# A change to a kernel

A Trainium2 kernel in Tile for eight cores. Each change is traced through the code before it is run; then its result is given, and at the end why.

## The inputs

From the reference program:

~~~python
kernel_name = 'mk_xattn_ffn_d1_seqx_r8_0a059a'
~~~

The reference program's inputs, by name, type and shape, before any split over the cores:

~~~text
x: bfloat16 [4, 256, 256]
ctx_1024: bfloat16 [4, 256, 128]
L0_xattn_in_proj_w: bfloat16 [256, 128]
L0_xattn_conv_w: bfloat16 [256, 4]
L0_xattn_conv_b: bfloat16 [256]
L0_xattn_x_proj_w: bfloat16 [40, 256]
L0_xattn_dt_proj_w: bfloat16 [256, 8]
L0_xattn_dt_proj_b: bfloat16 [256]
L0_xattn_A_log: bfloat16 [256, 16]
L0_xattn_D: bfloat16 [256]
L0_ffn_Wg: bfloat16 [256, 8]
L0_ffn_w1: bfloat16 [8, 256, 1024]
L0_ffn_w2: bfloat16 [8, 1024, 256]
~~~

## The kernel

This version passes the check below. Lines that stand in the diff are not repeated here, as marked.

~~~python
from concourse import mybir
import concourse.bass as bass
ALU = mybir.AluOpType
ACT = mybir.ActivationFunctionType
ENG = mybir.EngineType
BF = mybir.dt.bfloat16
F32 = mybir.dt.float32
RG = [list(range(8))]
AX = mybir.AxisListType.X
def input_shard_spec():
    batch = ("core_a", "core_b")
    return {
        "x": (batch, None, None),
        "ctx_1024": (batch, None, None),
        "L0_xattn_dt_proj_w": ("hbm", None),
        "L0_xattn_dt_proj_b": ("hbm",),
        "L0_xattn_A_log": ("hbm", None),
        "L0_xattn_D": ("hbm",),
        "L0_ffn_w1": (("core_a", "core_b", "hbm"), None, None),
# ... lines 20 to 39 stand in the diff
    ones = sb.tile([128, 256], BF, name="ones")
    V.memset(ones[:], 1.0)
    P.affine_select(out=ident[:], in_=ones[:, 0:128], compare_op=ALU.is_equal, fill=0.0, base=0, pattern=[[-1, 128]], channel_multiplier=1)
    ctx_sb = sb.tile([128, 2, 128], BF, name="ctx_sb")
    nc.sync.dma_start(out=ctx_sb[:], in_=ctx[0].rearrange("(t p) d -> p t d", p=128))
    ip = sb.tile([128, 2, 128], BF, name="ip")
# ... lines 46 to 164 stand in the diff
    pbc = ps.tile([128, 2, 256], F32, name="pbc", tag="bc", bufs=3)
    for j in range(2):
        for t in range(2):
            T.matmul(pbc[:, j, :], xpr[:, t, j].rearrange("p a n -> p (a n)"), u[:, t, :], start=(t == 0), stop=(t == 1))
    dtbf = sb.tile([128, 1], F32, name="dtbf")
    V.tensor_copy(dtbf[:], dtb[:])
    vb = sb.tile([128, 256], F32, name="vb")
    dl = sb.tile([128, 256], BF, name="dl")
# ... lines 173 to 325 stand in the diff
        for b in range(4):
# ... lines 327 to 341 stand in the diff
        cum = sb.tile([128, 4 * NCH], F32, name="cum")
        V.tensor_tensor_scan(cum[:], onesf[:], mflat, 0.0, ALU.mult, ALU.add)
        mb = sb.tile([128, 4 * NCH], BF, name="mb")
        V.tensor_copy(mb[:], mflat)
        cb2 = sb.tile([128, 4 * NCH], BF, name="cb2")
        V.tensor_tensor(cb2[:], cum[:], mflat, op=ALU.subtract)
        pp = ps.tile([128, 4 * NCH], F32, name="pp", tag="y", bufs=1)
# ... lines 349 to 397 stand in the diff
    def block(i):
# ... lines 399 to 406 stand in the diff
            S.activation(dst, src, ACT.Copy, scale=gf[:, b, c:c + 1])
        else:
            V.tensor_scalar(dst, src, gf[:, b, c:c + 1], None, op0=ALU.mult)
    def total(i):
        c, bs = pieces[i]
        n = 32 * len(bs)
        pf = ps.tile([128, n], F32, name="pf", tag="y", bufs=1)
# ... lines 414 to 428 stand in the diff
    down(1, 0, po)
    capacity()
    for b in range(4):
        gate(0, b, ct[0][:, b, :], "V")
    send(0)
    down(1, 1, po)
    gate(1, 0, po[:, 0, :], "V")
    gate(1, 1, po[:, 1, :], "A")
    send(1)
    po = ps.tile([128, 2, 256], F32, name="po", tag="out", bufs=2)
    down(1, 2, po)
    total(0)
    down(1, 3, po)
    gate(1, 2, po[:, 0, :], "V")
    gate(1, 3, po[:, 1, :], "A")
    send(2)
    total(1)
    total(2)
~~~

## The check

Each version is built for the chip and then run in the instruction-level simulator with its race detector on. The run must end, and the outputs must be finite and agree with the reference within bounds. A version can fail by a data race, a semaphore race, a deadlock, NaN or inf, wrong values, a read of memory that it has not written, or a refusal by the build. The simulator fills memory that was never written with NaN and refuses most reads of bytes that still belong to an earlier tile. Tile gives a tile its slot at its first write; tiles of one tag take their slots in the order in which the code first writes them, while other ready work may be reordered; a deadlock over slots is found when the kernel is built.

## Change 1, to the kernel above

~~~diff
--- before.py
+++ after.py
@@ -20,20 +20,22 @@
         "L0_ffn_w2": (("core_a", "core_b", "hbm"), None, None),
     }
 NCH = 2
-LC = 256 // NCH
 CAP = 320.0
 EPS = 1e-5
+CHUNKS = [(0, 64, 8), (64, 64, 8), (128, 128, 4)]
+GROUPS = [(0, 0), (0, 8), (1, 0), (1, 8), (2, 0), (2, 4), (2, 8), (2, 12)]
 def kernel(tc, ins, outs):
     nc = tc.nc
     with tc.sbuf_pool(name="sb", bufs=1) as sb, tc.sbuf_pool(name="wk", bufs=2) as wk, tc.psum_pool(name="ps", bufs=1) as ps:
-        every = [sb.tile([128, 8, LC], BF, name=f"every{c}") for c in range(NCH)]
+        ev01 = sb.tile([128, 2, 8, 64], BF, name="ev01")
+        ev2 = sb.tile([128, 8, 128], BF, name="ev2")
         widths = [128, 64, 64]
         red = [sb.tile([128, 8, n], BF, name=f"red{i}") for i, n in enumerate(widths)]
         fin = [sb.tile([128, 8, n], BF, name=f"fin{i}") for i, n in enumerate(widths)]
-        with tc.collective(replica_groups=RG, shared_outs=[t[:] for t in every + red + fin], sems=NCH + 6) as cc:
+        with tc.collective(replica_groups=RG, shared_outs=[t[:] for t in [ev01, ev2] + red + fin], sems=9) as cc:
             with tc.manual_schedule(engines={ENG.PE, ENG.DVE, ENG.Activation, ENG.Pool, ENG.SP}):
-                body(tc, nc, ins, outs[0], sb, wk, ps, cc, every, red, fin)
-def body(tc, nc, ins, out, sb, wk, ps, cc, every, red, fin):
+                body(tc, nc, ins, outs[0], sb, wk, ps, cc, ev01, ev2, red, fin)
+def body(tc, nc, ins, out, sb, wk, ps, cc, ev01, ev2, red, fin):
     x, ctx = ins["x"], ins["ctx_1024"]
     V, S, T, P = nc.vector, nc.scalar, nc.tensor, nc.gpsimd
     ident = sb.tile([128, 128], BF, name="ident")
@@ -46,119 +48,132 @@
     nc.scalar.dma_start(out=ip[:], in_=ins["L0_xattn_in_proj_w"].rearrange("(t p) d -> p t d", p=128))
     cw = sb.tile([128, 2, 4], BF, name="cw")
     nc.scalar.dma_start(out=cw[:], in_=ins["L0_xattn_conv_w"].rearrange("(t p) k -> p t k", p=128))
-    hs_ = nc.sync.partition_id() % 2
-    xr = sb.tile([128, 256], BF, name="xr")
-    nc.sync.dma_start(out=xr[:], in_=x[0, bass.ds(hs_ * 128, 128), :])
+    al = sb.tile([128, 16], BF, name="al")
+    nc.sync.dma_start(out=al[:], in_=ins["L0_xattn_A_log"][:, :])
+    xf = sb.tile([128, 2, 256], BF, name="xf")
+    nc.sync.dma_start(out=xf[:], in_=x[0].rearrange("(t p) d -> p t d", p=128))
     xp = sb.tile([40, 256], BF, name="xp")
-    nc.scalar.dma_start(out=xp[:], in_=ins["L0_xattn_x_proj_w"][:, :])
+    nc.sync.dma_start(out=xp[:], in_=ins["L0_xattn_x_proj_w"][:, :])
     cb = sb.tile([128, 2], BF, name="cb")
     nc.sync.dma_start(out=cb[:], in_=ins["L0_xattn_conv_b"].rearrange("(t p) -> p t", p=128))
     dtw = sb.tile([128, 8], BF, name="dtw")
-    nc.scalar.dma_start(out=dtw[:], in_=ins["L0_xattn_dt_proj_w"][:, :])
+    nc.sync.dma_start(out=dtw[:], in_=ins["L0_xattn_dt_proj_w"][:, :])
     dtb = sb.tile([128, 1], BF, name="dtb")
     nc.sync.dma_start(out=dtb[:], in_=ins["L0_xattn_dt_proj_b"].rearrange("(p o) -> p o", o=1))
-    al = sb.tile([16, 128], BF, name="al")
-    nc.sync.dma_start(out=al[:], in_=ins["L0_xattn_A_log"].rearrange("(t a) n -> t (a n)", t=16))
+    w1 = sb.tile([128, 2, 1024], BF, name="w1")
+    nc.sync.dma_start(out=w1[:], in_=ins["L0_ffn_w1"][0].rearrange("(t p) f -> p t f", p=128))
     dv = sb.tile([128, 1], BF, name="dv")
     nc.sync.dma_start(out=dv[:], in_=ins["L0_xattn_D"].rearrange("(p o) -> p o", o=1))
-    xc = sb.tile([128, 2, 128], BF, name="xc")
-    nc.sync.dma_start(out=xc[:], in_=x[0].rearrange("(t p) d -> p t d", p=128)[:, :, bass.ds(hs_ * 128, 128)])
     wg = sb.tile([128, 2, 8], BF, name="wg")
     nc.sync.dma_start(out=wg[:], in_=ins["L0_ffn_Wg"].rearrange("(t p) k -> p t k", p=128))
-    w1 = sb.tile([128, 2, 1024], BF, name="w1")
-    nc.sync.dma_start(out=w1[:], in_=ins["L0_ffn_w1"][0].rearrange("(t p) f -> p t f", p=128))
     w2 = sb.tile([128, 8, 256], BF, name="w2")
     nc.sync.dma_start(out=w2[:], in_=ins["L0_ffn_w2"][0].rearrange("(t p) d -> p t d", p=128))
+    S.preload_act_table_set("natural_log_exp_and_others")
+    an = sb.tile([128, 16], BF, name="an")
+    S.activation(an[:], al[:], ACT.Exp)
     S.preload_act_table_set("silu_and_others")
     wps = ps.tile([128, 256], F32, name="wps", tag="y", bufs=1)
     def keep_busy(n):
         for _ in range(n):
             T.matmul(wps[:], ones[:, 0:128], ones[:], start=True, stop=True)
     pidt = nc.tensor.partition_id()
-    keep_busy(8)
-    sel = sb.tile([128, 2048], BF, name="sel")
+    keep_busy(4)
+    pid = nc.vector.partition_id()
+    cwf = sb.tile([128, 8], F32, name="cwf")
+    dg = sb.tile([128, 8, 128], BF, name="dg")
+    cen = sb.tile([128, 128], BF, name="cen")
+    V.memset(cen[:], 1.0 / 256)
+    ncen = sb.tile([128, 128], BF, name="ncen")
+    V.memset(ncen[:], -1.0 / 256)
+    xin = sb.tile([128, 2, 4 + 256], BF, name="xin")
+    V.memset(xin[:, :, 0:4], 0.0)
+    wgx = sb.tile([128, 2, 9], BF, name="wgx")
+    V.memset(wgx[:], 1.0 / 256)
+    epsc = sb.tile([128, 2], F32, name="epsc")
+    V.memset(epsc[:, 0:1], EPS)
+    V.memset(epsc[:, 1:2], -0.5)
+    onesf = sb.tile([128, 4 * NCH], F32, name="onesf")
+    V.memset(onesf[:], 1.0)
     zb = sb.tile([128, 248], BF, name="zb")
     P.memset(zb[:], 1.0)
     P.affine_select(out=zb[:], in_=zb[:], compare_op=ALU.is_ge, fill=0.0, base=1920, pattern=[[-16, 248]], channel_multiplier=1)
     P.affine_select(out=zb[:], in_=zb[:], compare_op=ALU.is_ge, fill=0.0, base=15 - 1920, pattern=[[16, 248]], channel_multiplier=-1)
     ust = sb.tile([128, 128], BF, name="ust")
     P.affine_select(out=ust[:], in_=ones[:, 0:128], compare_op=ALU.is_gt, fill=0.0, base=0, pattern=[[1, 128]], channel_multiplier=-1)
-    pid = nc.vector.partition_id()
-    cen = sb.tile([128, 128], BF, name="cen")
-    V.memset(cen[:], 1.0 / 256)
-    ncen = sb.tile([128, 128], BF, name="ncen")
-    V.memset(ncen[:], -1.0 / 256)
-    cT = sb.tile([128, 256], BF, name="cT")
-    xin = sb.tile([128, 2, 4 + 256], BF, name="xin")
-    V.memset(xin[:, :, 0:4], 0.0)
-    wgx = sb.tile([128, 2, 9], BF, name="wgx")
-    V.memset(wgx[:], 1.0 / 256)
-    onesf = sb.tile([128, 4 * NCH], F32, name="onesf")
-    V.memset(onesf[:], 1.0)
-    epsc = sb.tile([128, 1], F32, name="epsc")
-    V.memset(epsc[:], EPS)
-    W = LC + 2
-    dA = [sb.tile([128, 16, W], F32, name=f"dA{c}") for c in range(NCH)]
-    db = [sb.tile([128, 16, W], F32, name=f"db{c}") for c in range(NCH)]
-    hh = [sb.tile([128, 16, W], BF, name=f"hh{c}") for c in range(NCH)]
-    V.tensor_copy(sel[:].rearrange("p (e n) -> p e n", n=16), ident[:].unsqueeze(2).broadcast_to([128, 128, 16]))
+    dA, db, hh = [], [], []
+    for s, (_, w, _) in enumerate(CHUNKS):
+        dA.append(sb.tile([128, 16, w + 2], F32, name=f"dA{s}"))
+        db.append(sb.tile([128, 16, w + 2], BF, name=f"db{s}"))
+        hh.append(sb.tile([128, 16, w + 2], BF, name=f"hh{s}"))
+        P.memset(dA[s][:, :, 0:2], 0.0)
+        P.memset(db[s][:, :, 0:2], 0.0)
+    sel = sb.tile([128, 128, 16], BF, name="sel")
+    selA = sb.tile([128, 128, 16], BF, name="selA")
+    idw = ident[:].unsqueeze(2).broadcast_to([128, 128, 16])
     idc = sb.tile([128, 128], BF, name="idc")
     V.tensor_tensor(idc[:], ident[:], cen[:], op=ALU.subtract)
     pt = ps.tile([128, 256], BF, name="pt", tag="pre", bufs=2)
     for t in range(2):
         T.transpose(pt[:, t * 128:(t + 1) * 128], ctx_sb[:, t, :], ident[:])
-    keep_busy(1)
+    cT = sb.tile([128, 256], BF, name="cT")
     V.tensor_copy(cT[:], pt[:])
     pip = ps.tile([128, 256], BF, name="pip", tag="pre", bufs=2)
     for t in range(2):
         T.transpose(pip[:, t * 128:(t + 1) * 128], ip[:, t, :], ident[:])
+    V.tensor_copy(cwf[:], cw[:].rearrange("p t k -> p (t k)"))
     ipT = sb.tile([128, 256], BF, name="ipT")
     V.tensor_copy(ipT[:], pip[:])
-    cwf = sb.tile([128, 8], F32, name="cwf")
-    V.tensor_copy(cwf[:], cw[:].rearrange("p t k -> p (t k)"))
-    dg = sb.tile([128, 8, 128], BF, name="dg")
-    keep_busy(2)
+    keep_busy(1)
     pxi = [ps.tile([128, 256], F32, name=f"pxi{t}", tag="bc", bufs=3) for t in range(2)]
     for t in range(2):
         T.matmul(pxi[t][:], ipT[:, t * 128:(t + 1) * 128], cT[:], start=True, stop=True)
-    px = ps.tile([128, 2, 40], BF, name="px", tag="pre", bufs=2)
-    for t in range(2):
-        T.transpose(px[:, t, :], xp[:, t * 128:(t + 1) * 128], ident[0:40, 0:40])
     for i in range(4):
         V.tensor_scalar(dg[:, i, :], ident[:], cwf[:, i:i + 1], None, op0=ALU.mult)
+    S.copy(xin[:, 1, 4:], pxi[1][:])
+    V.tensor_copy(xin[:, 0, 4:], pxi[0][:])
     for i in range(4, 8):
-        P.tensor_scalar(dg[:, i, :], ident[:], cwf[:, i:i + 1], None, op0=ALU.mult)
-    for c in range(NCH):
-        P.memset(dA[c][:, :, 0:2], 0.0)
-        P.memset(db[c][:, :, 0:2], 0.0)
-    S.copy(xin[:, 0, 4:], pxi[0][:])
-    S.copy(xin[:, 1, 4:], pxi[1][:])
+        V.tensor_scalar(dg[:, i, :], ident[:], cwf[:, i:i + 1], None, op0=ALU.mult)
+    px = ps.tile([128, 2, 40], BF, name="px", tag="pre", bufs=2)
+    for t in range(2):
+        T.transpose(px[:, t, :], xp[:, t * 128:(t + 1) * 128], ident[0:40, 0:40])
     pd = ps.tile([8, 128], BF, name="pd", tag="pre", bufs=2)
     T.transpose(pd[:], dtw[:], ident[:])
-    xpr = sb.tile([128, 2, 2, 8, 16], BF, name="xpr")
+    xr = sb.tile([128, 256], BF, name="xr")
+    V.tensor_copy(xr[:].unsqueeze(1), xf[:, bass.ds(pid % 2, 1), :])
+    st = sb.tile([128, 6], F32, name="st")
+    V.bn_stats(st[:], xr[:])
+    mv = sb.tile([128, 2], F32, name="mv")
+    V.bn_aggr(mv[:], st[:])
+    zr = sb.tile([128, 1], F32, name="zr")
+    zm = sb.tile([128, 1], F32, name="zm")
+    P.tensor_tensor(zr[:], mv[:, 1:2], epsc[:, 0:1], op=ALU.add)
+    P.tensor_tensor(zr[:], zr[:], epsc[:, 1:2], op=ALU.pow)
     dtT = sb.tile([8, 128], BF, name="dtT")
     V.tensor_copy(dtT[:], pd[:])
-    for t in range(2):
-        V.tensor_copy(xpr[:, t], px[:, t, 8:40].rearrange("p (j n) -> p j n", j=2).unsqueeze(2).broadcast_to([128, 2, 8, 16]))
     pu = [ps.tile([128, 256], F32, name=f"pu{t}", tag="out", bufs=2) for t in range(2)]
     u = sb.tile([128, 2, 256], BF, name="u")
     wdt = sb.tile([128, 2, 128], BF, name="wdt")
+    sz = sb.tile([128, 256], F32, name="sz")
+    xpr = sb.tile([128, 2, 2, 8, 16], BF, name="xpr")
+    pdt = ps.tile([128, 2, 128], F32, name="pdt", tag="bc", bufs=3)
     for t in range(2):
         for k in range(4):
             T.matmul(pu[t][:], dg[:, t * 4 + k, :], xin[:, t, k + 1:k + 257], start=(k == 0), stop=(k == 3))
         S.activation(u[:, t, :], pu[t][:], ACT.Silu, bias=cb[:, t:t + 1])
         if t == 0:
-            pdt = ps.tile([128, 2, 128], F32, name="pdt", tag="bc", bufs=3)
             for t_ in range(2):
                 T.matmul(pdt[:, t_, :], xp[0:8, t_ * 128:(t_ + 1) * 128], dtT[:], start=True, stop=True)
-            V.tensor_copy(wdt[:], pdt[:])
+    V.scalar_tensor_tensor(zm[:], mv[:, 0:1], -1.0, zr[:], op0=ALU.mult, op1=ALU.mult)
+    for t in range(2):
+        V.tensor_copy(xpr[:, t], px[:, t, 8:40].rearrange("p (j n) -> p j n", j=2).unsqueeze(2).broadcast_to([128, 2, 8, 16]))
+    V.tensor_copy(wdt[:], pdt[:])
+    S.activation(sz[:], xr[:], ACT.Silu, scale=zr[:], bias=zm[:])
     S.preload_act_table_set("natural_log_exp_and_others")
-    st = sb.tile([128, 6], F32, name="st")
-    V.bn_stats(st[:], xr[:])
-    mv = sb.tile([128, 2], F32, name="mv")
-    V.bn_aggr(mv[:], st[:])
-    pa = ps.tile([128, 16], BF, name="pa", tag="pre", bufs=2)
-    T.transpose(pa[:], al[:], ident[0:16, 0:16])
+    V.tensor_tensor(selA[:], idw, an[:].unsqueeze(1).broadcast_to([128, 128, 16]), op=ALU.mult)
+    pxt = ps.tile([128, 256], BF, name="pxt", tag="pre", bufs=2)
+    for t in range(2):
+        T.transpose(pxt[:, t * 128:(t + 1) * 128], xf[:, t, bass.ds((pidt % 2) * 128, 128)], ident[:])
+    xT = sb.tile([128, 256], BF, name="xT")
     pdl = ps.tile([128, 256], F32, name="pdl", tag="out", bufs=2)
     for t in range(2):
         T.matmul(pdl[:], wdt[:, t, :], u[:, t, :], start=(t == 0), stop=(t == 1))
@@ -173,153 +188,140 @@
     du = sb.tile([128, 256], BF, name="du")
     uo = sb.tile([128, 256], BF, name="uo")
     bc = sb.tile([128, 2, 256], BF, name="bc")
-    an = sb.tile([128, 16], F32, name="an")
-    def cols(c):
-        return slice(c * LC, (c + 1) * LC)
-    def delta_a(c):
-        V.tensor_scalar(vb[:, cols(c)], pdl[:, cols(c)], dtbf[:], 30.0, op0=ALU.add, op1=ALU.min)
-        S.activation(vb[:, cols(c)], vb[:, cols(c)], ACT.Exp)
-        S.activation(vb[:, cols(c)], vb[:, cols(c)], ACT.Ln, bias=1.0)
-    def delta_b(c):
-        V.scalar_tensor_tensor(dl[:, cols(c)], pdl[:, cols(c)], dtbf[:], vb[:, cols(c)], op0=ALU.add, op1=ALU.max)
-        V.tensor_tensor(du[:, cols(c)], dl[:, cols(c)], uo[:, cols(c)], op=ALU.mult)
-    S.activation(an[:], pa[:], ACT.Exp)
-    delta_a(0)
+    def half(c):
+        return slice(c * 128, (c + 1) * 128)
+    def delta_v(c):
+        V.tensor_scalar(vb[:, half(c)], pdl[:, half(c)], dtbf[:], 30.0, op0=ALU.add, op1=ALU.min)
+    def delta_s(c):
+        S.activation(vb[:, half(c)], vb[:, half(c)], ACT.Exp)
+        S.activation(vb[:, half(c)], vb[:, half(c)], ACT.Ln, bias=1.0)
+    def delta_u(c):
+        V.scalar_tensor_tensor(dl[:, half(c)], pdl[:, half(c)], dtbf[:], vb[:, half(c)], op0=ALU.add, op1=ALU.max)
+        V.tensor_tensor(du[:, half(c)], dl[:, half(c)], uo[:, half(c)], op=ALU.mult)
+    delta_v(0)
+    delta_s(0)
+    V.tensor_copy(uo[:].unsqueeze(1), u[:, bass.ds(pid % 2, 1), :])
+    V.tensor_copy(bc[:, 0, :], pbc[:, 0, :])
+    V.tensor_copy(sel[:], idw)
     keep_busy(2)
-    V.tensor_copy(uo[:].unsqueeze(1), u[:, bass.ds(pid % 2, 1), :])
-    V.tensor_scalar(an[:], an[:], -1.0, None, op0=ALU.mult)
-    V.tensor_copy(bc[:, 0, :], pbc[:, 0, :])
-    delta_b(0)
-    x2 = [sb.tile([128, LC], BF, name=f"x2_{c}") for c in range(NCH)]
-    pys = {}
-    hcs = {}
-    def bcast_dA(c, g):
-        pdb = ps.tile([128, 4, LC], F32, name="pdb", tag="bc", bufs=3)
-        for t in range(4 * g, 4 * g + 4):
-            T.matmul(pdb[:, t - 4 * g, :], sel[:, t * 128:(t + 1) * 128], dl[:, cols(c)], start=True, stop=True)
-        for t in range(4 * g, 4 * g + 4):
-            S.activation(dA[c][:, t, 2:], pdb[:, t - 4 * g, :], ACT.Exp, scale=an[:, t:t + 1])
-    def bcast_du(c, g):
-        pdu = ps.tile([128, 4, LC], F32, name="pdu", tag="bc", bufs=3)
-        for t in range(4 * g, 4 * g + 4):
-            T.matmul(pdu[:, t - 4 * g, :], sel[:, t * 128:(t + 1) * 128], du[:, cols(c)], start=True, stop=True)
-        return pdu
-    def scan_group(c, g, pdu):
-        s = slice(4 * g, 4 * g + 4)
-        if c:
-            V.tensor_copy(db[c][:, s, 1:2], hh[c - 1][:, s, W - 1:W])
-        V.tensor_tensor(db[c][:, s, 2:], pdu[:], bc[:, 0, cols(c)].unsqueeze(1).broadcast_to([128, 4, LC]), op=ALU.mult)
-        V.tensor_tensor_scan(hh[c][:, s, :].rearrange("p t l -> p (t l)"), dA[c][:, s, :].rearrange("p t l -> p (t l)"), db[c][:, s, :].rearrange("p t l -> p (t l)"), 0.0, ALU.mult, ALU.add)
-        hc = wk.tile([128, 4, LC], BF, name="hc", bufs=3)
-        eng = P if g < 3 else V
-        eng.tensor_tensor(hc[:], hh[c][:, s, 2:], bc[:, 1, cols(c)].unsqueeze(1).broadcast_to([128, 4, LC]), op=ALU.mult)
-        hcs[c, g] = hc
-    def y_group(c, g):
-        if g == 0:
-            py = ps.tile([128, LC], F32, name="py", tag="y", bufs=1)
-            pys[c] = py
-            T.matmul(py[:], dd[:], uo[:, cols(c)], start=True, stop=False)
-        for t in range(4 * g, 4 * g + 4):
-            T.matmul(pys[c][:], zb[:, 120 - 8 * t:248 - 8 * t], hcs[c, g][:, t - 4 * g, :], start=False, stop=(t == 15))
-    def finish_x2(c):
-        ym = wk.tile([128, LC], F32, name="ym")
-        V.tensor_tensor(ym[:], pys[c][:], sz[:, cols(c)], op=ALU.mult)
-        V.tensor_tensor(x2[c][:], ym[:], xT[:, cols(c)], op=ALU.add)
-        inc = cc.remote_dma_broadcast_einops(every[c][:], x2[c][:], remote_sem=cc.sems[c], repeat="R p f -> S p R f")
-        cc.wait_inc(cc.sems[c], inc, acquire=[every[c][:]])
+    delta_u(0)
+    dd = sb.tile([128, 128], BF, name="dd")
+    dvf = sb.tile([128, 1], F32, name="dvf")
+    x2 = [sb.tile([128, 128], BF, name=f"x2_{c}") for c in range(NCH)]
+    pys, hcs, pdus = {}, {}, {}
+    def gr(g):
+        s, t0 = GROUPS[g]
+        l0, w, nt = CHUNKS[s]
+        return s, t0, nt, l0, w
+    def bc_dA(g):
+        s, t0, nt, l0, w = gr(g)
+        pdb = ps.tile([128, nt, w], F32, name="pdb", tag="bc", bufs=3)
+        for t in range(t0, t0 + nt):
+            T.matmul(pdb[:, t - t0, :], selA[:, t * 8:(t + 1) * 8, :].rearrange("p e n -> p (e n)"), dl[:, l0:l0 + w], start=True, stop=True)
+        return pdb
+    def ex_dA(g, pdb):
+        s, t0, nt, l0, w = gr(g)
+        S.activation(dA[s][:, t0:t0 + nt, 2:], pdb[:], ACT.Exp, scale=-1.0)
+    def bc_du(g):
+        s, t0, nt, l0, w = gr(g)
+        pdu = ps.tile([128, nt, w], F32, name="pdu", tag="bc", bufs=3)
+        for t in range(t0, t0 + nt):
+            T.matmul(pdu[:, t - t0, :], sel[:, t * 8:(t + 1) * 8, :].rearrange("p e n -> p (e n)"), du[:, l0:l0 + w], start=True, stop=True)
+        pdus[g] = pdu
+    def ev_du(g):
+        s, t0, nt, l0, w = gr(g)
+        d = wk.tile([128, nt, w], BF, name="dub", bufs=3)
+        S.copy(d[:], pdus[g][:])
+        pdus[g] = d
+    def bm(g):
+        s, t0, nt, l0, w = gr(g)
+        V.tensor_tensor(db[s][:, t0:t0 + nt, 2:], pdus[g][:], bc[:, 0, l0:l0 + w].unsqueeze(1).broadcast_to([128, nt, w]), op=ALU.mult)
+    def scan(g):
+        s, t0, nt, l0, w = gr(g)
+        r = slice(t0, t0 + nt)
+        if s:
+            wp = CHUNKS[s - 1][1] + 2
+            V.tensor_copy(db[s][:, r, 1:2], hh[s - 1][:, r, wp - 1:wp])
+        V.tensor_tensor_scan(hh[s][:, r, :].rearrange("p t l -> p (t l)"), dA[s][:, r, :].rearrange("p t l -> p (t l)"), db[s][:, r, :].rearrange("p t l -> p (t l)"), 0.0, ALU.mult, ALU.add)
+    def cm(g, eng):
+        s, t0, nt, l0, w = gr(g)
+        hc = wk.tile([128, nt, w], BF, name="hc", bufs=3)
+        eng.tensor_tensor(hc[:], hh[s][:, t0:t0 + nt, 2:], bc[:, 1, l0:l0 + w].unsqueeze(1).broadcast_to([128, nt, w]), op=ALU.mult)
+        hcs[g] = hc
+    def ysum(g):
+        s, t0, nt, l0, w = gr(g)
+        if t0 == 0:
+            pys[s] = ps.tile([128, w], F32, name="py", tag="y", bufs=1)
+            T.matmul(pys[s][:], dd[:], uo[:, l0:l0 + w], start=True, stop=False)
+        for t in range(t0, t0 + nt):
+            T.matmul(pys[s][:], zb[:, 120 - 8 * t:248 - 8 * t], hcs[g][:, t - t0, :], start=False, stop=(t == 15))
+    every = [ev01[:, 0], ev01[:, 1], ev2[:]]
+    def finish_x2(s):
+        l0, w, _ = CHUNKS[s]
+        xs = x2[l0 // 128][:, l0 % 128:l0 % 128 + w]
+        ym = wk.tile([128, w], F32, name="ym")
+        V.tensor_tensor(ym[:], pys[s][:], sz[:, l0:l0 + w], op=ALU.mult)
+        V.tensor_tensor(xs, ym[:], xT[:, l0:l0 + w], op=ALU.add)
+        inc = cc.remote_dma_broadcast_einops(every[s], xs, remote_sem=cc.sems[s], repeat="R p f -> S p R f")
+        cc.wait_inc(cc.sems[s], inc, acquire=[every[s]])
     w1c = sb.tile([128, 2, 1024], BF, name="w1c")
     def center(t, q):
         pc = ps.tile([128, 512], F32, name="pc", tag="pre", bufs=2)
         T.matmul(pc[:], idc[:], w1[:, t, q * 512:(q + 1) * 512], start=True, stop=False)
         T.matmul(pc[:], ncen[:], w1[:, 1 - t, q * 512:(q + 1) * 512], start=False, stop=True)
         S.copy(w1c[:, t, q * 512:(q + 1) * 512], pc[:])
-    dd = sb.tile([128, 128], BF, name="dd")
-    dvf = sb.tile([128, 1], F32, name="dvf")
-    xT = sb.tile([128, 256], BF, name="xT")
-    zr = sb.tile([128, 1], F32, name="zr")
-    zm = sb.tile([128, 1], F32, name="zm")
-    zn = sb.tile([128, 256], F32, name="zn")
-    sz = sb.tile([128, 256], F32, name="sz")
-    for g in range(4):
-        bcast_dA(0, g)
-        pdu = bcast_du(0, g)
-        if g == 0:
-            V.tensor_copy(bc[:, 1, :], pbc[:, 1, :])
-            V.tensor_copy(dvf[:], dv[:])
-            V.tensor_scalar(dd[:], ident[:], dvf[:], None, op0=ALU.mult)
+    hs = [sb.tile([128, 8, 4, 128], BF, name=f"hs{c}") for c in range(NCH)]
+    ct = [sb.tile([128, 4, 256], BF, name=f"ct{c}") for c in range(NCH)]
+    def rhs(s, t):
+        return every[s].rearrange("p (b t) l -> p t b l", t=2)[:, t]
+    def relu(dst, src, eng):
+        if eng == "A":
+            S.activation(dst, src, ACT.Relu)
         else:
-            y_group(0, g - 1)
-        scan_group(0, g, pdu)
-        if g == 0:
-            S.activation(zr[:], mv[:, 1:2], ACT.Ln, bias=epsc[:])
-            S.activation(zr[:], zr[:], ACT.Exp, scale=-0.5)
-            V.scalar_tensor_tensor(zm[:], mv[:, 0:1], -1.0, zr[:], op0=ALU.mult, op1=ALU.mult)
-        if g == 1:
-            P.tensor_scalar(zn[:], xr[:], zr[:], zm[:], op0=ALU.mult, op1=ALU.add)
-            S.activation(sz[:], zn[:], ACT.Exp, scale=-1.0)
-            S.activation(sz[:], sz[:], ACT.Ln, bias=1.0)
-            S.activation(sz[:], sz[:], ACT.Exp, scale=-1.0)
-            P.tensor_tensor(sz[:], sz[:], zn[:], op=ALU.mult)
-            pxt = ps.tile([128, 256], BF, name="pxt", tag="pre", bufs=2)
+            V.tensor_scalar(dst, src, 0.0, None, op0=ALU.max)
+    def up01(s, fp, eng="A"):
+        ph = ps.tile([128, 2, 4, 64], F32, name="ph", tag="pre", bufs=2)
+        for j in range(2):
+            f = 2 * fp + j
             for t in range(2):
-                T.transpose(pxt[:, t * 128:(t + 1) * 128], xc[:, t, :], ident[:])
-            S.copy(xT[:], pxt[:])
-        if g == 2:
-            delta_a(1)
-            delta_b(1)
-    center(0, 0)
-    center(1, 0)
-    y_group(0, 3)
-    finish_x2(0)
-    center(0, 1)
-    center(1, 1)
-    pg = ps.tile([128, 2, 8], F32, name="pg", tag="pre", bufs=2)
-    for t in range(2):
-        T.matmul(pg[:, t, :], idc[:], wg[:, t, :], start=True, stop=False)
-        T.matmul(pg[:, t, :], ncen[:], wg[:, 1 - t, :], start=False, stop=True)
-    S.copy(wgx[:, :, 0:8], pg[:])
-    hs = [sb.tile([128, 8, 4 * LC], BF, name=f"hs{c}") for c in range(NCH)]
-    ct = [sb.tile([128, 4, 256], BF, name=f"ct{c}") for c in range(NCH)]
-    def up(c, f, eng):
-        ph = ps.tile([128, 4, LC], F32, name="ph", tag="pre", bufs=2)
+                T.matmul(ph[:, j], w1c[:, t, f * 128:(f + 1) * 128], rhs(s, t), start=(t == 0), stop=(t == 1))
+        relu(hs[0][:, 2 * fp:2 * fp + 2, :, s * 64:(s + 1) * 64], ph[:], eng)
+    def up2(f, eng="A"):
+        ph = ps.tile([128, 4, 128], F32, name="ph", tag="pre", bufs=2)
         for t in range(2):
-            T.matmul(ph[:], w1c[:, t, f * 128:(f + 1) * 128], every[c][:].rearrange("p (b t) l -> p t b l", t=2)[:, t], start=(t == 0), stop=(t == 1))
-        src = ph[:].rearrange("p b l -> p (b l)")
-        if eng == "A":
-            S.activation(hs[c][:, f, :], src, ACT.Relu)
-        else:
-            V.tensor_scalar(hs[c][:, f, :], src, 0.0, None, op0=ALU.max)
+            T.matmul(ph[:], w1c[:, t, f * 128:(f + 1) * 128], rhs(2, t), start=(t == 0), stop=(t == 1))
+        relu(hs[1][:, f], ph[:], eng)
     def down(c, b, po):
         for f in range(8):
-            T.matmul(po[:, b % 2, :], hs[c][:, f, b * LC:(b + 1) * LC], w2[:, f, :], start=(f == 0), stop=(f == 7))
+            T.matmul(po[:, b % 2, :], hs[c][:, f, b, :], w2[:, f, :], start=(f == 0), stop=(f == 7))
     maskall = sb.tile([128, 4, NCH], F32, name="maskall")
     gall = sb.tile([128, 4, NCH], F32, name="gall")
-    sqs = {}
-    def square(c, eng):
-        sq = wk.tile([128, 8, LC], BF, name="sq")
-        if eng is S:
-            S.activation(sq[:], every[c][:], ACT.Square)
-        else:
-            eng.tensor_tensor(sq[:], every[c][:], every[c][:], op=ALU.mult)
-        sqs[c] = sq
-    def route_mm(c):
+    sq01 = sb.tile([128, 2, 8, 64], BF, name="sq01")
+    sq2 = sb.tile([128, 8, 128], BF, name="sq2")
+    def tokens(c, r):
+        return ev01[:, :, r, :] if c == 0 else ev2[:, r, :]
+    def tokens_sq(c, r):
+        return sq01[:, :, r, :] if c == 0 else sq2[:, r, :]
+    def route(c):
         pr = ps.tile([128, 4, 10], F32, name="pr", tag="y", bufs=1)
         for b in range(4):
             for t in range(2):
-                T.matmul(pr[:, b, 0:9], every[c][:, 2 * b + t, :], wgx[:, t, :], start=(t == 0), stop=(t == 1))
+                T.matmul(pr[:, b, 0:9], tokens(c, 2 * b + t), wgx[:, t, :], start=(t == 0), stop=(t == 1))
             for t in range(2):
-                T.matmul(pr[:, b, 9:10], sqs[c][:, 2 * b + t, :], cen[:, 0:1], start=(t == 0), stop=(t == 1))
+                T.matmul(pr[:, b, 9:10], tokens_sq(c, 2 * b + t), cen[:, 0:1], start=(t == 0), stop=(t == 1))
+        yield
         rt = wk.tile([128, 4, 10], F32, name="rt")
         V.tensor_copy(rt[:], pr[:])
-        return rt
-    def route(c, rt):
         var = wk.tile([128, 4, 1], F32, name="var")
         V.tensor_tensor(var[:], rt[:, :, 8:9], rt[:, :, 8:9], op=ALU.mult)
         V.tensor_tensor(var[:], rt[:, :, 9:10], var[:], op=ALU.subtract)
         V.tensor_scalar(var[:], var[:], 0.0, EPS, op0=ALU.max, op1=ALU.add)
+        yield
         rstd = wk.tile([128, 4, 1], F32, name="rstd")
         S.activation(rstd[:], var[:], ACT.Ln)
+        yield
         S.activation(rstd[:], rstd[:], ACT.Exp, scale=-0.5)
+        yield
         lg = wk.tile([128, 4, 8], F32, name="lg")
         V.tensor_tensor(lg[:], rt[:, :, 0:8], rstd[:].broadcast_to([128, 4, 8]), op=ALU.mult)
         mx = wk.tile([128, 4, 8], F32, name="mx")
@@ -327,15 +329,18 @@
             V.max(mx[:, b, :], lg[:, b, :])
         ex = wk.tile([128, 4, 8], F32, name="ex")
         V.tensor_tensor(ex[:], lg[:], mx[:, :, 0:1].broadcast_to([128, 4, 8]), op=ALU.subtract)
+        V.tensor_tensor(maskall[:, :, c:c + 1], lg[:, :, bass.ds(pid, 1)], mx[:, :, 1:2], op=ALU.is_ge)
+        yield
         S.activation(ex[:], ex[:], ACT.Exp)
-        V.tensor_tensor(maskall[:, :, c:c + 1], lg[:, :, bass.ds(pid, 1)], mx[:, :, 1:2], op=ALU.is_ge)
+        yield
         sm = wk.tile([128, 4], F32, name="sm")
         V.tensor_reduce(sm[:], ex[:], AX, ALU.add)
+        g1 = wk.tile([128, 4, 1], F32, name="g1")
+        V.tensor_tensor(g1[:], ex[:, :, bass.ds(pid, 1)], rstd[:], op=ALU.mult)
         V.reciprocal(sm[:], sm[:])
-        g1 = wk.tile([128, 4, 1], F32, name="g1")
-        V.tensor_tensor(g1[:], ex[:, :, bass.ds(pid, 1)], sm[:].unsqueeze(2), op=ALU.mult)
-        V.tensor_tensor(g1[:], g1[:], rstd[:], op=ALU.mult)
-        V.tensor_tensor(gall[:, :, c:c + 1], g1[:], maskall[:, :, c:c + 1], op=ALU.mult)
+        V.tensor_tensor(g1[:], g1[:], maskall[:, :, c:c + 1], op=ALU.mult)
+        V.tensor_tensor(gall[:, :, c:c + 1], g1[:], sm[:].unsqueeze(2), op=ALU.mult)
+        yield
     gf = sb.tile([128, 4, NCH], F32, name="gf")
     def capacity():
         mflat = maskall[:].rearrange("p b c -> p (b c)")
@@ -349,49 +354,126 @@
         T.matmul(pp[:], ust[:], mb[:], start=True, stop=False)
         T.matmul(pp[:], ones[:, 0:128], cb2[:], start=False, stop=True)
         V.scalar_tensor_tensor(gf[:].rearrange("p b c -> p (b c)"), pp[:], CAP, gall[:].rearrange("p b c -> p (b c)"), op0=ALU.is_lt, op1=ALU.mult)
-    bcast_dA(1, 0)
-    pd0 = bcast_du(1, 0)
-    scan_group(1, 0, pd0)
-    bcast_dA(1, 1)
-    pd1 = bcast_du(1, 1)
-    scan_group(1, 1, pd1)
-    for f in range(3):
-        up(0, f, "A")
-    y_group(1, 0)
-    bcast_dA(1, 2)
-    pd2 = bcast_du(1, 2)
-    scan_group(1, 2, pd2)
-    for f in range(3, 6):
-        up(0, f, "A")
-    bcast_dA(1, 3)
-    pd3 = bcast_du(1, 3)
-    y_group(1, 1)
-    scan_group(1, 3, pd3)
-    for f in range(6, 8):
-        up(0, f, "A")
+    b0 = bc_dA(0)
+    ex_dA(0, b0)
+    bc_du(0)
+    b1 = bc_dA(1)
+    ex_dA(1, b1)
+    bm(0)
+    V.tensor_copy(bc[:, 1, :], pbc[:, 1, :])
+    bc_du(1)
+    bm(1)
+    b2 = bc_dA(2)
+    ex_dA(2, b2)
+    scan(0)
+    bc_du(2)
+    V.tensor_copy(dvf[:], dv[:])
+    V.tensor_scalar(dd[:], ident[:], dvf[:], None, op0=ALU.mult)
+    V.tensor_copy(xT[:], pxt[:])
+    center(0, 0)
+    cm(0, P)
+    scan(1)
+    b3 = bc_dA(3)
+    ex_dA(3, b3)
+    center(1, 0)
+    ysum(0)
+    cm(1, V)
+    bm(2)
+    center(0, 1)
+    ysum(1)
+    finish_x2(0)
+    center(1, 1)
+    bc_du(3)
+    pg = ps.tile([128, 2, 8], F32, name="pg", tag="pre", bufs=2)
+    for t in range(2):
+        T.matmul(pg[:, t, :], idc[:], wg[:, t, :], start=True, stop=False)
+        T.matmul(pg[:, t, :], ncen[:], wg[:, 1 - t, :], start=False, stop=True)
+    S.copy(wgx[:, :, 0:8], pg[:])
+    delta_v(1)
+    delta_s(1)
+    scan(2)
+    cm(2, P)
+    delta_u(1)
+    bm(3)
+    scan(3)
+    up01(0, 0)
+    b4 = bc_dA(4)
+    ex_dA(4, b4)
+    bc_du(4)
+    up01(0, 1)
+    up01(0, 2)
+    ysum(2)
+    bc5 = bc_dA(5)
+    cm(3, V)
+    bm(4)
+    up01(0, 3)
+    ex_dA(5, bc5)
+    ysum(3)
+    finish_x2(1)
+    P.tensor_tensor(sq01[:, 0], ev01[:, 0], ev01[:, 0], op=ALU.mult)
+    scan(4)
+    cm(4, P)
+    bc_du(5)
+    ev_du(5)
+    bm(5)
+    scan(5)
+    P.tensor_tensor(sq01[:, 1], ev01[:, 1], ev01[:, 1], op=ALU.mult)
+    b6 = bc_dA(6)
+    ex_dA(6, b6)
+    bc_du(6)
+    ev_du(6)
+    bm(6)
+    cm(5, P)
+    up01(1, 0)
+    up01(1, 1)
+    r0 = route(0)
+    next(r0)
+    b7 = bc_dA(7)
+    ex_dA(7, b7)
+    bc_du(7)
+    scan(6)
+    cm(6, P)
+    next(r0)
+    next(r0)
+    ysum(4)
+    up01(1, 2)
+    next(r0)
+    bm(7)
+    scan(7)
+    up01(1, 3)
+    ysum(5)
     po = ps.tile([128, 2, 256], F32, name="po", tag="out", bufs=2)
     down(0, 0, po)
-    y_group(1, 2)
+    ysum(6)
+    cm(7, V)
     down(0, 1, po)
     S.copy(ct[0][:, 0:2, :], po[:])
-    y_group(1, 3)
-    finish_x2(1)
-    square(0, P)
+    next(r0)
+    next(r0)
+    ysum(7)
+    finish_x2(2)
     po = ps.tile([128, 2, 256], F32, name="po", tag="out", bufs=2)
     down(0, 2, po)
     down(0, 3, po)
     S.copy(ct[0][:, 2:4, :], po[:])
-    up(1, 0, "A")
-    square(1, V)
-    rt0 = route_mm(0)
-    up(1, 1, "A")
-    route(0, rt0)
-    up(1, 2, "A")
-    rt1 = route_mm(1)
-    up(1, 3, "A")
-    route(1, rt1)
-    for f in range(4, 8):
-        up(1, f, "A")
+    next(r0)
+    V.tensor_tensor(sq2[:], ev2[:], ev2[:], op=ALU.mult)
+    up2(0)
+    up2(1)
+    r1 = route(1)
+    next(r1)
+    next(r1)
+    up2(2)
+    next(r1)
+    up2(3)
+    next(r1)
+    up2(4)
+    next(r1)
+    up2(5)
+    next(r1)
+    up2(6)
+    next(r1)
+    up2(7)
     cs = [sb.tile([128, 8, 128], BF, name=f"cs{c}") for c in range(NCH)]
     NQ = 3
     pieces = [(0, [0, 1, 2, 3]), (1, [0, 1]), (1, [2, 3])]
@@ -399,8 +481,8 @@
         c, bs = pieces[i]
         return cs[c][:, 2 * bs[0]:2 * bs[-1] + 2, :].rearrange("p a d -> p (a d)").rearrange("p (s f) -> p s f", s=8)
     def send(i):
-        inc = cc.remote_dma_broadcast_einops(red[i][:], block(i), remote_sem=cc.sems[NCH + i], rearrange="R p S f -> S p R f")
-        cc.wait_inc(cc.sems[NCH + i], inc, acquire=[red[i][:]])
+        inc = cc.remote_dma_broadcast_einops(red[i][:], block(i), remote_sem=cc.sems[3 + i], rearrange="R p S f -> S p R f")
+        cc.wait_inc(cc.sems[3 + i], inc, acquire=[red[i][:]])
     def gate(c, b, src, eng):
         dst = cs[c][:, 2 * b:2 * b + 2, :].rearrange("p a d -> p (a d)")
         if eng == "A":
@@ -414,15 +496,15 @@
         if len(bs) == 4:
             T.matmul(pf[:], x2[c][:], ident[:], start=True, stop=False)
         else:
-            T.matmul(pf[:], every[c][:, bass.ds(pidt // 2 + 2 * bs[0], 1), :].rearrange("p o l -> p (o l)"), ident[:, bass.ds((pidt % 2) * n, n)], start=True, stop=False)
+            T.matmul(pf[:], ev2[:, bass.ds(pidt // 2 + 2 * bs[0], 1), :].rearrange("p o l -> p (o l)"), ident[:, bass.ds((pidt % 2) * n, n)], start=True, stop=False)
         for r in range(8):
             T.matmul(pf[:], ident[:], red[i][:, r, :], start=False, stop=(r == 7))
         fo = sb.tile([128, n], BF, name=f"fo{i}")
         V.tensor_copy(fo[:], pf[:])
-        inc = cc.remote_dma_broadcast_einops(fin[i][:], fo[:], remote_sem=cc.sems[NCH + NQ + i], repeat="R p f -> S p R f")
-        cc.wait_inc(cc.sems[NCH + NQ + i], inc, acquire=[fin[i][:]])
+        inc = cc.remote_dma_broadcast_einops(fin[i][:], fo[:], remote_sem=cc.sems[3 + NQ + i], repeat="R p f -> S p R f")
+        cc.wait_inc(cc.sems[3 + NQ + i], inc, acquire=[fin[i][:]])
         nc.sync.dma_start(
-            out=out[bs[0]:bs[-1] + 1, c * LC:(c + 1) * LC, :].rearrange("b l d -> l b d"),
+            out=out[bs[0]:bs[-1] + 1, c * 128:(c + 1) * 128, :].rearrange("b l d -> l b d"),
             in_=fin[i][:].rearrange("p r f -> p (r f)").rearrange("p (b d) -> p b d", d=256),
         )
     po = ps.tile([128, 2, 256], F32, name="po", tag="out", bufs=2)
~~~

### Trace

1. Hunks in order.
 - Header: `every{c}` becomes `ev01` [128,2,8,64] and `ev2` [128,8,128]; `sems=9`; CHUNKS and GROUPS replace LC.
 - Loads: `xf` replaces `xr`/`xc`; `al` becomes [128,16]; an early Exp writes `an`.
 - Setup: `epsc` has two columns, `dA`/`db`/`hh` are per chunk with `db` bf16, and `sel` is joined by `selA`.
 - Front end: `zr` on Pool with `pow`, `sz` by Silu, `pxt` by a dynamic PE slice.
 - Scan helpers: PSUM tags bc, y, pre; wk tags hc, dub, ym.
 - `route` becomes a generator; the main sequence is rewritten; semaphore indices are 3+i and 6+i.

2. Semaphores. `cc.sems[s]` takes s=0..2, `send` takes 3..5, and `cc.sems[3 + NQ + i]` takes 6..8. That is nine indices, each used by one broadcast and one `wait_inc`, against `sems=9`. No index is shared between two broadcasts in flight.

3. Input halves. `xf[:, t, :]` holds token rows t*128+p. The old `xr` was rows hs*128 onward, which is `xf[:, bass.ds(pid % 2, 1), :]`, copied into `xr[:].unsqueeze(1)` of shape [128,1,256]. The old `xc` is `xf[:, t, (pidt%2)*128 ...]`, the slice that is now transposed. `pid` is defined before its first use on V, and `pidt` before PE uses it. Values agree.

4. Does folding A into the selector preserve the decay? Output row (a,n) of tile t is the sum over p of ident[p,8t+a]*an[p,n]*dl[p,l], so an[8t+a,n]*dl[8t+a,l]; then `ACT.Exp, scale=-1.0`. The old path put dl through `sel` and scaled by -exp(A_log) at the same row. These are equal up to bf16 rounding of `an`. `selA` is written on V before `bc_dA(0)`; `sel` before `bc_du(0)`.

5. Normalization. `P.tensor_tensor(zr[:], mv[:, 1:2], epsc[:, 0:1], op=ALU.add)` then `pow` with -0.5 gives (var+EPS)^-0.5. Both `epsc` columns are memset, and every operand is SBUF, as Pool requires. Whether Pool's elementwise instruction takes `pow` the Trainium skill does not say; this stays a residual doubt. `sz` is Silu(zr*x+zm), which equals the old zn*sigmoid(zn). It stands under the preloaded silu set, before the second `natural_log_exp_and_others` preload; `an` uses Exp under the first such preload.

6. Scan chunks. Row length is w+2, with columns 0:2 of `dA` and `db` zeroed on Pool. Group 0: tiles 0..7, width 64, column 1 carry 0. Group 2 copies `hh[0][:, 0:8, 65:66]` into `db[1]` column 1; since dA there is 0, h becomes the carry. Group 7: tiles 12..15, w=128, wp=66, again index 65, written by scan(3), which precedes on V. `bm` writes only columns 2 onward, so every scanned byte is written. Mixed fp32/bf16 scan inputs are converted on read by VectorE.

7. PSUM tag bc, three slots, each tile 8*64*4 or 4*128*4 = 2048 bytes. First writes: pxi0, pxi1, pdt, pbc, pdb0, pdu0, pdb1, pdu1, pdb2, and so on. Taking slots in rotation as a working assumption:
 - pdb1 needs pbc free, ended by `V.tensor_copy(bc[:, 1, :], pbc[:, 1, :])`. On V that follows bm(0), whose pdu0 is earlier on PE. No cycle.
 - Middle: pdb4 needs pdu2, freed by bm(2), which stands on V before finish_x2(0). pdb5 needs pdu3, freed by bm(3), which follows delta_u(1); delta_s(1) on S sits behind center copies whose matmuls precede on PE.
 - Last: pdb7 needs pdu5, freed by `ev_du(5)`; pdu7 needs pdb6, freed by ex_dA(6).
 Each release stands earlier in the code than the write that needs it. If another free slot is chosen, the wait only shortens.

8. Tag y has one slot: wps, py0, py1, pr0, py2, pr1, pp, pf. Could pr0 and py2 block each other? The first `next(r0)` issues pr after finish_x2(1) read py1; the second runs `V.tensor_copy(rt[:], pr[:])`; only then comes ysum(4). py2 is read by finish_x2(2) before r1 starts. The order is serial and closed.

9. Tag pre, under the same rotation assumption: pt, pip, px, pd, pxt, four pc, pg, then ph. pxt waits on the `xpr` copies of px, which need nothing later on PE. center(1,0) waits on `V.tensor_copy(xT[:], pxt[:])`, issued after scan(0), whose inputs b0 and pdu0 precede. The later ones are freed by S in PE order. Tag out: pu0, pu1, pdl, po; pdl's last reader delta_u(1) precedes the first po by far.

10. Tag hc, three slots. cm(3) needs ysum(0), cm(4) ysum(1), cm(5) ysum(2), cm(6) ysum(3), cm(7,V) ysum(4); each is earlier in the code. Pool stalls at `sq01[:, 0]` and `sq01[:, 1]` for remote data, but the sends of chunks 0 and 1 depend only on cm(0..3), already past. All cores run the same order, so no cross-core cycle forms.

11. Generator count. `route` has seven yields. r0 is advanced 1, 2, 1, 2, 1 = 7; r1 is advanced 2 and then once after up2(2) through up2(6) = 7. Thus `gall` and `maskall` are filled for both c before `capacity()`.

12. Gathered data. `rhs(0,t)` is [128,4,64], and `ph[:, j]` is [128,4,64]: 256 columns, two per bank. The j=0 pair of matmuls finishes before j=1 starts, so the bank-wide bit clearing that the Trainium skill describes for `first_mm` on the PSUM page cuts no open sum. The relu destination is [128,2,4,64]. All f of `hs[0]`, both 64-token halves, are written before `down(0, 0, po)`.

13. Is `tokens(0, r)` = `ev01[:, :, r, :]` a legal stationary operand? It is [128,2,64] with steps 512 and 1: 128 columns, partitions in dim 0 only, order s*64+l, matching tokens 0..127. Other stationaries are flattened, and this one cannot be. The Trainium skill says an operand is step/count pairs in a 4-D layout, on the SBUF page, which holds two free dims. Later dims stay inside the row, so addressing is right. A builder restriction is not shown.

14. Ordering of the shared tile. Broadcast 1 writes bytes of `ev01[:, 1]` while up01(0,*) reads `ev01[:, 0]`; the two are disjoint 1024-byte runs per partition. Reads of each half follow its own `acquire=[every[s]]`. `x2[0]` is filled in two disjoint halves, and total(0) reads both afterwards. SBUF growth is a few KiB, without a formable total.

15. Weighing. No certain fault was found. The riskiest new access is the strided read of `ev01` by `route(0)`, closed by `cc.wait_inc(cc.sems[s], inc, acquire=[every[s]])` for both halves and by step 13's layout. Residual doubts are Pool `pow`, the two-dim stationary at build, and added bf16 rounding in `db` and `dub` near the routing mask. The forecast is a pass.

Verdict before the run: it passes the check (chance of passing: 73 in 100).

### Result

The version was refused by the build.

~~~text
AssertionError: matmul: the stationary operand (lhsT) lowers to [[1024, 128], [512, 2], [1, 64]], which must be a [K, M] pattern with exactly one free dimension (got 3 dims including the partition dim); slice or rearrange lhsT so its free dims merge (the compiler back end: "RHS AP can only have one free dimension")
~~~

## Trying a fix

Step 13 of the trace raised this as a doubt: the pattern `[[1024, 128], [512, 2], [1, 64]]` is `tokens(0, r)` = `ev01[:, :, r, :]`, two runs of 64 lying 8*64 = 512 elements apart, which cannot merge. `sq01[:, :, r, :]` has the same pattern. Both stationaries need 128 adjacent columns per source row.

~~~diff
--- before.py
+++ after.py
@@ -297,10 +297,11 @@
     maskall = sb.tile([128, 4, NCH], F32, name="maskall")
     gall = sb.tile([128, 4, NCH], F32, name="gall")
-    sq01 = sb.tile([128, 2, 8, 64], BF, name="sq01")
+    tk01 = sb.tile([128, 8, 128], BF, name="tk01")
+    sq01 = sb.tile([128, 8, 128], BF, name="sq01")
     sq2 = sb.tile([128, 8, 128], BF, name="sq2")
     def tokens(c, r):
-        return ev01[:, :, r, :] if c == 0 else ev2[:, r, :]
+        return tk01[:, r, :] if c == 0 else ev2[:, r, :]
     def tokens_sq(c, r):
-        return sq01[:, :, r, :] if c == 0 else sq2[:, r, :]
+        return sq01[:, r, :] if c == 0 else sq2[:, r, :]
     def route(c):
         pr = ps.tile([128, 4, 10], F32, name="pr", tag="y", bufs=1)
@@ -411,5 +412,6 @@
     ysum(3)
     finish_x2(1)
-    P.tensor_tensor(sq01[:, 0], ev01[:, 0], ev01[:, 0], op=ALU.mult)
+    P.tensor_copy(tk01[:, :, 0:64], ev01[:, 0])
+    P.tensor_tensor(sq01[:, :, 0:64], ev01[:, 0], ev01[:, 0], op=ALU.mult)
     scan(4)
     cm(4, P)
@@ -418,5 +420,6 @@
     bm(5)
     scan(5)
-    P.tensor_tensor(sq01[:, 1], ev01[:, 1], ev01[:, 1], op=ALU.mult)
+    P.tensor_copy(tk01[:, :, 64:128], ev01[:, 1])
+    P.tensor_tensor(sq01[:, :, 64:128], ev01[:, 1], ev01[:, 1], op=ALU.mult)
     b6 = bc_dA(6)
     ex_dA(6, b6)
~~~

Each row of `tk01` and `sq01` holds 128 adjacent tokens in the order s*64+l, so both stationaries have one free dimension. The broadcasts keep their destinations. The copies stand beside the squares that already wait for the same counts, and all four writes precede `route(0)`. `tk01` adds 2048 bytes per partition. What remains is a fault later in the build, or a routing mask moved by the bf16 rounding in `db`; neither is shown, so a pass is likelier than not. Chance of passing: 77 in 100.

The patched version passed the check.

The pass confirms that routing with one free dimension per stationary operand builds and stays within bounds, though not on a chip. The patch cures the fault for the check. It costs two Pool copies and 2048 bytes a partition. The cause's "need 128 adjacent columns per source row" is too strong: 64-column matmuls on each half of `ev01` would also have one free dimension.

## Why change 1 failed

The rule comes from the message: the stationary operand of a plain matmul like these (no DoubleRow) must lower to a [K, M] pattern with exactly one free dimension. Before the change, `every[c][:, 2 * b + t, :]` and `sqs[c][:, 2 * b + t, :]` kept it, because one source's tokens of a whole half lay in a single contiguous run. Splitting the first half into two chunks, each holding all eight sources, broke up that run.

On a chip. The build refuses this version, so no program exists and nothing reaches a chip.

The trace in hindsight. Step 13 went wrong. It formed the failing operand ("[128,2,64] with steps 512 and 1"), noted that it "cannot be" flattened, and closed with "A builder restriction is not shown", so an absence of a rule served as a pass. The 4-D operand layout it cited is general and does not settle what the weight load accepts. The Trainium skill's TensorE page, in its limits for fast weight load, gives the weights a single column step. The printed code flattens `sel`, `selA` and `xpr` before using them as stationary operands, as the step itself remarked. Both hinted at one free dim. The step also never looked at `tokens_sq`, which has the same pattern.

Step 7's claim that "Each release stands earlier in the code than the write that needs it" is false for one tile: under its rotation `pdb1` takes the slot of `pbc`, whose last reader `V.tensor_copy(bc[:, 1, :], pbc[:, 1, :])` is written after `bc_dA(1)`. That step's own bullet shows there is still no cycle. Its size of 2048 bytes for each tile is also wrong for `pxi0`, `pxi1` and `pdt`, which hold 256 fp32 values, 1024 bytes; the rotation does not depend on it.

Step 14's "SBUF growth is a few KiB, without a formable total" is false too. The printed shapes give the change in the total, and with change 1 it falls: `db` in bf16 gives back 8256 bytes a partition and the dropped `zn` 1024, more than `selA` (4096), `dub` (3072) and the smaller additions take. The `tk01` of the patched version comes on top of that.

The other doubts of step 15 did not come true: the patched version keeps the Pool `pow` and the bf16 `db` and `dub`, and it passed.

To carry over. When a tile's layout is changed so that a matmul's stationary slice gains a dimension, write out its lowered step/count pairs and check that the free dims merge into one; a moving operand's legality says nothing about the stationary one.
